# A change to a kernel

A Trainium2 kernel in raw Bass. Each change is traced through the code before it is run; then its result is given, and at the end why.

## The inputs

From the reference program:

~~~python
kernel_name = 'mk_perceiver_d1_seqx_r4_5efe26'
~~~

The reference program's inputs, by name, type and shape:

~~~text
x: float32 [1, 256, 512]
ctx_2048: float32 [1, 4096, 512]
mask_BxS2_bk0: bool [1, 4096]
L0_attn_w_qkv: float32 [512, 1536]
L0_attn_w_out: float32 [512, 512]
L0_attn_q_gain: float32 [16]
L0_ffn_gate_w: float32 [512, 64]
L0_ffn_gate_proj_w: float32 [64, 512, 192]
L0_ffn_up_proj_w: float32 [64, 512, 192]
L0_ffn_down_proj_w: float32 [64, 192, 512]
~~~

## The kernel

This version passes the check below. Parts that the changes do not touch are left out, as marked.

~~~python
import numpy as np
import concourse.bass as bass
from concourse import mybir
from contextlib import ExitStack
F32 = mybir.dt.float32
BF16 = mybir.dt.bfloat16
F32R = mybir.dt.float32r
I32 = mybir.dt.int32
U8 = mybir.dt.uint8
ALU = mybir.AluOpType
ACT = mybir.ActivationFunctionType
AX = mybir.AxisListType
P = 128
TOK, D = 256, 512
TH = TOK // P
DC = D // P
# ... lines 17 to 20 left out
HEADS, HD = 16, 32
HG = 4
EXP_N, TOPK, INTER = 64, 8, 192
TEAM = 4
TEAMS = EXP_N // TEAM
BLK = P // TEAM
RING = 4
LAPS = TEAMS // RING
EARLY = 3
FIXED = EARLY * TEAM
LATE = TEAMS - EARLY
AHEAD = 20000
MAIN_I = P
TAIL_I = INTER - MAIN_I
EPS_LN, EPS_UNIT = 1e-5, 1e-6
# ... lines 36 to 41 stand in the diff
    es = ExitStack()
    with es:
        def sb(name, shape, dt=F32):
            return es.enter_context(nc.sbuf_tensor(name, shape, dt))
        def sem(name):
            return es.enter_context(nc.semaphore(name))
        psum = es.enter_context(nc.psum_tensor("psum", [P, 8, 512], F32))
        bank = [psum[:, i, :] for i in range(8)]
        ident = sb("ident", [P, P])
        ident_b = sb("ident_b", [P, P], BF16)
        causal_b = sb("causal_b", [P, 3, P], BF16)
        order_row = sb("order_row", [EXP_N, EXP_N])
        order_col = sb("order_col", [EXP_N, 1])
        turn_row = sb("turn_row", [EXP_N, EXP_N])
        warm = sb("warm", [1, 1])
# ... lines 57 to 66 stand in the diff
        ones_f = sb("ones_f", [P, HD])
        later_b = sb("later_b", [P, TH, TOK], BF16)
        col_i = sb("col_i", [P, 1])
        row8 = sb("row8", [NG, NG])
        x_sb = sb("x_sb", [P, TH, D])
        xn = sb("xn", [P, TH, D])
        xnT = sb("xnT", [P, DC, TOK])
# ... lines 74 to 86 left out
        after = sb("after", [NG, 1])
        before = sb("before", [NG, 1])
        plan = sb("plan", [1, 16], I32)
        any_valid = sb("any_valid", [P, 1])
        GU_W = DC * INTER
        DOWN_AT = 2 * GU_W
        TAIL_AT = DOWN_AT + D
        SLOT_W = TAIL_AT + D // 2
        TEAM_W = TEAM * SLOT_W
        store = sb("store", [P, RING * TEAM_W + 7168])
        def carver(at, end):
            pos = [at]
            def carve(shape, dt=F32):
                n = int(np.prod(shape[1:])) * (4 if dt == F32 else 2) // 4
                assert pos[0] + n <= end, (pos, n, end)
                a = store[:, pos[0]:pos[0] + n]
                pos[0] += n
                if dt != F32:
                    a = a.bitcast(dt)
                names = "abcd"[:len(shape) - 1]
                if len(names) > 1:
                    a = a.rearrange(f"p ({' '.join(names)}) -> p {' '.join(names)}",
                                    **{k: v for k, v in zip(names[:-1], shape[1:])})
                return a
            return carve
        ring = [store[:, r * TEAM_W:(r + 1) * TEAM_W].rearrange("p (e n) -> p e n", e=TEAM) for r in range(RING)]
        LAST = EARLY * TEAM_W
        END = RING * TEAM_W + 7168
        carve = carver(LAST - TEAM_W, LAST)
# ... lines 116 to 118 left out
        carve = carver(LAST, END)
# ... lines 120 to 123 left out
        carve = carver(LAST + DC * 4 * D, END)
# ... lines 125 to 129 left out
        qkT = carve([P, HG, 2 * TOK])
        carve = carver(LAST, LAST + DC * 3 * D)
        s_probs = carve([P, 2, 4, 3 * P])
        s_probsT = carve([P, 3, 4, P])
        y_inv = carve([P, TOK])
        carve = carver(RING * TEAM_W, END)
        xparts = carve([P, TH, 3, DC, P], BF16)
        rest = carve([P, TH, DC, P])
# ... lines 138 to 141 left out
        size = carve([P, 1])
        turn = carve([P, EXP_N])
        chosen_b = carve([P, TH, EXP_N], BF16)
# ... lines 145 to 159 stand in the diff
        hid_twice = hid[:, P:].rearrange("p (r h) -> p r h", h=2)
        hidT = carve([P, 3, P])
        m_run = sb("m_run", [P, TH])
# ... lines 163 to 168 left out
        r_sum = sb("r_sum", [P, TH, 2])
        r_pair = sb("r_pair", [P, TH])
# ... lines 171 to 191 left out
        turns = sb("turns", [1, EXP_N], I32)
        cnt_i = sb("cnt_i", [1, TEAMS], I32)
        radix = sb("radix", [1, TEAMS])
        lane_radix = sb("lane_radix", [1, EXP_N])
# ... lines 196 to 202 stand in the diff
        s_gpc = sem("gpsimd_chain")
        s_dve = sem("dve_chain")
# ... lines 205 to 261 left out
        s_rw = sem("router_weights_ready")
# ... lines 263 to 266 left out
        s_tnp = sem("tables_in_turn_order_in_psum")
        s_tn = sem("tables_in_turn_order")
        s_warm = sem("silu_table_in")
        s_htt = sem("tails_of_hid_turned")
# ... lines 271 to 273 left out
        s_xp = sem("third_parts_ready")
        s_trn = sem("turn_table_ready")
        s_lst = sem("turn_lists_in_psum")
        s_cnt = sem("rounds_and_team_words_ready")
        s_pks = sem("packed_counts_ready")
        s_set = sem("presets_ready")
# ... lines 280 to 291 stand in the diff
        s_xg = sem("gathered_in_psum")
        s_xgc = sem("gathered_ready")
        s_w = [sem(f"weights_loaded_{r}") for r in range(RING)]
        s_gu = sem("gate_up_in_psum")
        s_si = sem("silu_ready")
        s_h = sem("hidden_ready")
        s_htp = sem("hiddenT_in_psum")
        s_ht = sem("hiddenT_ready")
        s_y = sem("expert_out_in_psum")
        s_ws = sem("slot_weight_ready")
        s_yh = sem("weighted_out_first_part")
        s_yl = sem("weighted_out_second_part")
# ... lines 304 to 309 left out
        class Chain:
            def __init__(self, eng, s, base=0):
                self.eng, self.s, self.base, self.n = eng, s, base, 0
            def step(self, ins, wait=True):
                self.n += 1
                ins.then_inc(self.s, 1)
                if wait:
                    self.wait()
            def wait(self):
# ... lines 319 to 321 left out
        def _(sp):
# ... lines 323 to 363 left out
            done = sp.alloc_register("sp_done")
            sp.reg_mov(done, 0)
            def reload(q, r):
                sp.reg_add(done, done, (sp.snap(left) & 7) + 1)
                sp.reg_mov(left, sp.snap(left) >> 3)
                team = team_of(word_of(q))
# ... lines 370 to 388 left out
        def rotate(eng, ch, h, src, dst, parts):
            cos = cs_sb[:, h, 0, :].unsqueeze(1).to_broadcast([P, HEADS // 2, HD // 2])
            sin = cs_sb[:, h, 1, :].unsqueeze(1).to_broadcast([P, HEADS // 2, HD // 2])
            pairs, out = (t.rearrange("p (a d) -> p a d", d=2 * HD) for t in (src, dst))
# ... lines 393 to 421 left out
        def _(pool):
# ... lines 423 to 430 left out
            pool.affine_select(out=later_b[:, :, :], in_=later_b[:, :, :], compare_op=ALU.is_gt, fill=0.0,
                               base=0, pattern=[[-P, TH], [1, TOK]], channel_multiplier=-1).then_inc(s_const, 1)
# ... lines 433 to 451 left out
            pairs = turn_row[:, FIXED:EXP_N - TEAM].rearrange("p (m k j) -> p m k j", k=2, j=TEAM)
# ... lines 453 to 457 left out
            pool.iota(slot_no[:, :, :], pattern=[[BLK, TOK // BLK], [1, BLK]], base=1, channel_multiplier=0,
                      allow_small_or_imprecise_dtypes=True).then_inc(s_tables, 1)
            pool.wait_ge(s_small, 32)
            for h in range(TH):
                pool.wait_ge(s_rawq, h + 1)
                if h:
                    pool.wait_ge(s_rotq, h)
                    ch.wait()
                rotate(pool, ch, h, qk_n[:, h, 0:D], qk_n[:, h, 0:D], rotq).then_inc(s_rotq, 1)
            pool.memset(place_T[:, :].bitcast(F32), 0.0).then_inc(s_mt, 1)
            pool.memset(y_parts[:, :, :].bitcast(F32), 0.0).then_inc(s_yl, 1)
            for q in range(TEAMS // 2):
                pool.memset(radix[:, q::TEAMS // 2], float(8 ** q)).then_inc(s_set, 1)
            for j in range(TEAM):
# ... lines 472 to 529 stand in the diff
            for h in range(TH):
                dve.memset(bank[4 + 2 * h], 0.0).then_inc(s_o, 1)
            ch.step(dve.memset(o_acc, 0.0), wait=False)
            ch.step(dve.memset(alpha[:, :], 0.0), wait=False)
            ch.step(dve.memset(l_run[:, :], 0.0), wait=False)
            ch.step(dve.memset(m_run[:, :], LOWEST), wait=False)
            dve.wait_ge(s_const, 4)
            ch.step(dve.tensor_copy(col_b[:, :], col_i[0:EXP_N, :]), wait=False)
            dve.wait_ge(s_mask, 16)
            dve.tensor_reduce(flag_b[:, :], mask_u8[:, :], AX.X, ALU.max).then_inc(s_flag, 1)
            dve.wait_ge(s_flag, 1)
            ch.step(dve.tensor_copy(flag[:, :], flag_b[:, :]), wait=False)
            ch.step(dve.tensor_scalar(bias8[:, :], mask_u8[:, :], 1.0, BIG, ALU.subtract, ALU.mult))
            dve.wait_ge(s_pos, 1)
            ch.step(dve.tensor_scalar(after[:, :], col_i[0:NG, :], bank[2][0:NG, 1:2], bank[2][0:NG, 0:1], ALU.add, ALU.subtract))
            ch.step(dve.tensor_scalar(before[:, :], bank[2][0:NG, 0:1], after[:, :], flag[:, :], ALU.subtract, ALU.mult))
            dve.tensor_scalar(pick_b[:, :], row8[:, :], after[:, :], before[:, :], ALU.subtract, ALU.is_equal).then_inc(s_pick, 1)
            ch.step(dve.tensor_scalar(pick[:, :], row8[:, :], after[:, :], before[:, :], ALU.subtract, ALU.is_equal), wait=False)
            ch.step(dve.tensor_scalar(any_valid[:, :], bank[2][:, 1:2], 1.0, None, ALU.min), wait=False)
            ch.step(dve.memset(plan[:, :], 0))
            half_n = plan[0:1, 15:16]
            ch.step(dve.tensor_scalar(half_n, bank[2][0:1, 1:2], 1.0, None, ALU.add))
# ... lines 552 to 560 left out
            for half in range(2):
                ch.step(dve.tensor_reduce(side[:, half:half + 1], ident[:, half::2], AX.X, ALU.add), wait=False)
            ch.step(dve.tensor_reduce(lane[:, :], ident[:, :].rearrange("p (e s) -> p e s", e=TEAM), AX.X, ALU.add), wait=False)
            for h in range(TH):
                ch.step(dve.tensor_scalar(tok_b[:, h:h + 1], col_i[:, :], float(h * P), None, ALU.add), wait=False)
            dve.wait_ge(s_plan, 1)
            n = dve.value_load(plan[0:1, 15:16], min_val=1, max_val=NG // 2)
            STEPS = 13
            with dve.Fori(0, n) as i:
                lc = Chain(dve, s_dvl, base=i * STEPS)
                for h in range(TH):
                    dve.wait_ge(s_o, 2 * i + h + 1)
                    dve.scalar_tensor_tensor(o_acc[:, h], o_acc[:, h], alpha[:, h:h + 1], bank[4 + 2 * h],
                                             ALU.mult, ALU.add).then_inc(s_oc, 1)
# ... lines 575 to 581 left out
                def first_max(h):
# ... lines 583 to 585 left out
                    lc.step(dve.tensor_tensor(m_low[:, hs], m_run[:, hs], m_grp[:, 0, hs], ALU.max), wait=False)
                def second_max(h):
# ... lines 588 to 591 left out
                    lc.step(dve.tensor_tensor(m_new[:, hs], m_low[:, hs], m_grp[:, 1, hs], ALU.max))
                    dve.tensor_tensor(m_diff[:, hs], m_run[:, hs], m_new[:, hs], ALU.subtract).then_inc(s_md, 1)
# ... lines 594 to 603 left out
                copy_probsT(1)
                dve.wait_ge(s_md, 2 * i + 2)
                lc.step(dve.tensor_copy(m_run[:, :], m_new[:, :]), wait=False)
                dve.wait_ge(s_al, 2 * i + 2)
                lc.step(dve.tensor_tensor(l_old[:, :], l_run[:, :], alpha[:, :], ALU.mult), wait=False)
                lc.step(dve.tensor_tensor(r_pair[:, :], r_sum[:, :, 0], r_sum[:, :, 1], ALU.add))
                lc.step(dve.tensor_tensor(l_run[:, :], l_old[:, :], r_pair[:, :], ALU.add))
                lc.step(dve.reciprocal(o_scale[:, :], l_run[:, :]))
                assert lc.n == STEPS, lc.n
            ch.step(dve.tensor_scalar(o_scale[:, :], o_scale[:, :], any_valid[:, :], None, ALU.mult))
            ch.step(dve.tensor_tensor(a_scale[:, :], alpha[:, :], o_scale[:, :], ALU.mult))
            for h in range(TH):
                ch.step(dve.scalar_tensor_tensor(x_sb[:, h], o_acc[:, h], a_scale[:, h:h + 1], x_sb[:, h],
                                                 ALU.mult, ALU.add), wait=False)
            ch.wait()
            for h in range(TH):
                dve.wait_ge(s_o, 2 * n + h + 1)
                dve.scalar_tensor_tensor(x_sb[:, h], bank[4 + 2 * h], o_scale[:, h:h + 1], x_sb[:, h],
                                         ALU.mult, ALU.add).then_inc(s_x1, 1)
# ... lines 623 to 627 left out
            for h in range(TH):
                dve.wait_ge(s_sq, 2 * h + 2)
                keys = qk_n[:, h, D:2 * D]
                ch.step(rotate(dve, ch, h, bank[3 * h + 1], keys, rotk), wait=False)
# ... lines 632 to 642 left out
                ch.step(dve.tensor_scalar(q_neg[:, h], head_r[:, h, 0:HEADS], -1.0, None, ALU.mult), wait=False)
# ... lines 644 to 646 left out
            def row_max(u):
# ... lines 648 to 651 left out
                ch.step(dve.tensor_reduce(top[:, 1, heads], psum[:, banks, 0:2 * P], AX.X, ALU.max), wait=False)
# ... lines 653 to 657 left out
            for g in range(HG):
# ... lines 659 to 666 left out
                if g + 1 < HG:
                    dve.wait_ge(s_pv, g + 1)
                    ch.step(dve.reciprocal(y_inv, bank[1][:, TOK:2 * TOK]))
                    dve.tensor_tensor(xnT[:, g, :], bank[1][:, 0:TOK], y_inv, ALU.mult).then_inc(s_yn, 1)
            halves = [slice(h * P, (h + 1) * P) for h in range(TH)]
            for h, half in enumerate(halves):
                dve.wait_ge(s_den, h + 1)
                ch.step(dve.reciprocal(y_inv[:, half], bank[2 + h][:, half]), wait=False)
            for h, half in enumerate(halves):
                dve.wait_ge(s_pv, HG + h)
                ch.wait()
# ... lines 678 to 693 left out
            ch.step(dve.tensor_reduce(rsum[:, :], rexp, AX.X, ALU.add))
            ch.step(dve.reciprocal(rsum[:, :], rsum[:, :]))
            dve.tensor_tensor(rw, rexp, rsum[:, :].unsqueeze(2).to_broadcast([P, TH, EXP_N]), ALU.mult).then_inc(s_rw, 1)
# ... lines 697 to 699 left out
            ch.step(dve.tensor_scalar(size_key[0:EXP_N], n_col, float(EXP_N), order_col[:, :], ALU.mult, ALU.add), wait=False)
            ch.step(dve.scalar_tensor_tensor(size_keys[0:EXP_N], n_row, float(EXP_N), order_row[:, :], ALU.mult, ALU.add), wait=False)
            ch.step(dve.tensor_copy(size[0:EXP_N], n_col))
            ch.step(dve.tensor_scalar(larger[0:EXP_N], size_keys[0:EXP_N], size_key[0:EXP_N], None, ALU.is_gt))
            ch.step(dve.tensor_reduce(place[0:EXP_N], larger[0:EXP_N], AX.X, ALU.add))
            dve.tensor_scalar(turn[0:EXP_N], turn_row[:, :], place[0:EXP_N], None, ALU.is_equal).then_inc(s_trn, 1)
            dve.wait_ge(s_rank, 1)
            dve.scalar_tensor_tensor(rank, bank[2][:, 0:TH * EXP_N].rearrange("p (h e) -> p h e", h=TH), 1.0,
                                     chosen_b, ALU.add, ALU.mult).then_inc(s_rk, 1)
# ... lines 709 to 719 stand in the diff
            ch.step(dve.tensor_scalar(cnt_i[:, :], cnt_i[:, :], BLK.bit_length() - 1, None, ALU.arith_shift_right))
# ... lines 721 to 748 stand in the diff
                                      bank[0][:, INTER + MAIN_I:2 * INTER].unsqueeze(2).to_broadcast([P, TAIL_I, 2]),
                                      ALU.mult).then_inc(s_h, 1)
                    dve.wait_ge(s_htp, v + 1)
                    dve.tensor_copy(hidT[:, 0], bank[1][:, 0:P]).then_inc(s_ht, 1)
# ... lines 753 to 766 stand in the diff
            dve.wait_ge(s_mm, 1)
            dve.tensor_copy(x_sb[:, 0], bank[4]).then_inc(s_fin, 1)
        @block.scalar
        def _(act):
# ... lines 771 to 773 left out
            act.activation(half_of_xnT(0), chunks(5), ACT.Copy).then_inc(s_xna, 1)
            act.wait_ge(s_plan, 1)
            n = act.value_load(plan[0:1, 15:16], min_val=1, max_val=NG)
            with act.Fori(0, n) as i:
                def copy_ctxT(j):
                    for c in (0, 2):
                        act.wait_ge(s_t, 2 * DC * i + DC * j + c + 1)
                        act.activation(ctxT[:, j, c], bank[c], ACT.Copy).then_inc(s_ta, 1)
                def exps(h):
                    act.wait_ge(s_nb, 2 * i + h + 1)
                    for j in range(2):
                        act.activation(probs[:, h, j], bank[4 + 2 * h + j], ACT.Exp, bias=nbias[:, h:h + 1], scale=XSCALE,
                                       accum_out=r_sum[:, h, j:j + 1]).then_inc(s_p, 1)
# ... lines 787 to 789 left out
                def copy_probsT(h):
                    act.wait_ge(s_pt, 4 * i + 2 * h + 1)
                    act.activation(probsT[:, h, 0], bank[2 * h].rearrange("p (k t) -> p k t", k=KC), ACT.Copy).then_inc(s_pta, 1)
# ... lines 793 to 801 left out
            act.activation(half_of_xnT(0), chunks(5), ACT.Copy).then_inc(s_xna, 1)
            for h in range(TH):
                act.wait_ge(s_qkv, 2 * h + 1)
                act.activation(qk_n[:, h, 0:D], bank[3 * h], ACT.Copy).then_inc(s_rawq, 1)
# ... lines 806 to 827 left out
            for g in range(HG):
                if g:
                    act.wait_ge(s_pv, g)
                for j in range(2):
                    act.wait_ge(s_spt, 3 * g + j + 1)
                    act.activation(s_probsT[:, j], bank[PT_BANKS[j]].rearrange("p (r t) -> p r t", r=4), ACT.Copy).then_inc(s_spa, 1)
# ... lines 834 to 836 left out
            def first_parts(h):
                act.wait_ge(s_xn, 2 * TH + h + 1)
                act.activation(xparts[:, h, 0], xn[:, h].rearrange("p (q c) -> p c q", c=DC), ACT.Copy).then_inc(s_xp1, 1)
            def second_parts(h):
                act.wait_ge(s_xr1, h + 1)
                act.activation(xparts[:, h, 1], rest[:, h], ACT.Copy).then_inc(s_xp2, 1)
            def copy_xnT(h):
                act.wait_ge(s_xnt, 2 * TH + h + 1)
                act.activation(half_of_xnT(h), chunks(6 + h), ACT.Copy).then_inc(s_xna, 1)
            first_parts(0)
            copy_xnT(0)
            act.activation(x_sb[:, 0], bank[4], ACT.Copy).then_inc(s_x2, 1)
# ... lines 849 to 855 left out
            def copy_gathered():
                act.activation(xs, bank[3].rearrange("p (c s) -> p c s", c=DC), ACT.Copy).then_inc(s_xgc, 1)
            act.wait_ge(s_flp, 2)
# ... lines 859 to 864 stand in the diff
            act.activation(warm[:, :], ntop[0:1, 0:1], ACT.Silu).then_inc(s_warm, 1)
            def rounds_of(q):
                count = act.value_load(rounds[0:1, bass.ds(q, 1)], min_val=1, max_val=TOK // BLK)
                with act.Fori(0, count):
# ... lines 869 to 884 stand in the diff
        @block.tensor
        def _(pe):
# ... lines 887 to 896 left out
            n = pe.value_load(plan[0:1, 15:16], min_val=1, max_val=NG // 2)
            pe.wait_ge(s_xna, 1)
            with pe.Fori(0, n) as i:
# ... lines 900 to 1009 left out
            for g in range(HG):
# ... lines 1011 to 1035 left out
                if g + 1 < HG:
                    weigh(bank[1], values, first_rows + second_rows)
                    weigh(bank[1][:, TOK:], ones, first_rows + second_rows).then_inc(s_pv, 1)
# ... lines 1039 to 1050 left out
                last.then_inc(s_op, 1)
            def keep_clock(b, times):
                for _ in range(times):
# ... lines 1054 to 1071 stand in the diff
                    if stop:
                        last.then_inc(s_mm, 1)
            pe.wait_ge(s_ch, 2)
            for dst, left, right in ((bank[3][0:EXP_N, EXP_N:2 * EXP_N], lambda h: ones_b[:, 0:EXP_N], lambda h: chosen_b[:, h]),
                                     (bank[3][0:EXP_N, 0:1], lambda h: chosen_b[:, h], lambda h: ones_b[:, 0:1])):
                for h in range(TH):
                    last = pe.matmul(dst, left(h), right(h), start=(h == 0), stop=(h == TH - 1))
# ... lines 1079 to 1088 left out
            def gather(chosen_slots):
                for c in range(DC):
                    for k, (part, h) in enumerate((part, h) for part in range(3) for h in range(TH)):
                        last = pe.matmul(bank[3][:, c * P:(c + 1) * P],
                                         xparts[:, h, part, c, :], chosen_slots[:, h * P:(h + 1) * P], start=(k == 0), stop=(k == 3 * TH - 1))
                last.then_inc(s_xg, 1)
            pe.wait_ge(s_rw, 1)
            flip(0)
            pe.wait_ge(s_trn, 1)
            pe.matmul(bank[1][0:1, 0:EXP_N], col_i[0:EXP_N, :], turn[0:EXP_N], start=True, stop=True)
            pe.matmul(bank[1][0:1, EXP_N:2 * EXP_N], size[0:EXP_N], turn[0:EXP_N], start=True, stop=True).then_inc(s_lst, 1)
            pe.wait_ge(s_rk, 1)
            flip(1)
            pe.wait_ge(s_xp, 2)
            pe.wait_ge(s_pk, 1)
            gather(picks)
            def row_numbers(slot):
                for h in range(TH):
                    last = pe.matmul(bank[7][:, 0:1], picks[:, bass.ds(slot * TOK + h * P, P)], tok_b[:, h:h + 1],
# ... lines 1108 to 1186 stand in the diff
            pe.wait_ge(s_yl, pe.snap(step) + 1)
            mix(1, stop=True)
_INS = ['x', 'ctx_2048', 'mask_BxS2_bk0', 'L0_attn_w_qkv', 'L0_attn_w_out', 'L0_attn_q_gain', 'L0_ffn_gate_w',
        'L0_ffn_gate_proj_w', 'L0_ffn_up_proj_w', 'L0_ffn_down_proj_w']
def kernel(**inputs):
# ... lines 1192 to 1197 left out
    for name in _INS:
        a = _np.ascontiguousarray(inputs[name])
        arrays[f"in_{name}_dram"] = a
        args.append(nc.dram_tensor(f"in_{name}_dram", a.shape, _mybir.dt.from_np(a.dtype), kind="ExternalInput").ap())
# ... lines 1202 to 1204 left out
    args.append(nc.dram_tensor("rope_dram", (TOK, 2, HD // 2), _mybir.dt.float32, kind="ExternalInput").ap())
    args.append(nc.dram_tensor("out_0_dram", (1, TOK, D), _mybir.dt.float32, kind="ExternalOutput").ap())
# ... lines 1207 to 1209 left out
~~~

## The check

Each version is built for the chip and then run in the instruction-level simulator with its race detector on. The run must end, and the outputs must be finite and agree with the reference within bounds. A version can fail by a data race, a semaphore race, a deadlock, NaN or inf, wrong values, a read of memory that it has not written, or a refusal by the build. The simulator fills memory that was never written with NaN and refuses most reads of bytes that still belong to an earlier tile. The race detector takes semaphore waits and drains, with what follows from them, as order. Queue order serves between TensorE's matmuls and transposes, except in the row-tile case below; on another engine it does not order a compute instruction's write after an earlier compute instruction's read, whatever the distance. It also counts as data races, when nothing orders them, two engines on one PSUM bank and 32-partition quadrant, reads included; two matmuls from different row tiles of one tiling mode into one bank and quadrant; and two Pool instructions in which different Q7 cores both read or both write the same 16 partitions, the cores being counted from each operand's start partition. A wait on an engine's compute instruction covers its earlier compute instructions. Most reads of SBUF or PSUM bytes last written under another tensor's name are refused, padding included.

## Change 1, to the kernel above

~~~diff
--- before.py
+++ after.py
@@ -36,6 +36,7 @@
 XSCALE = float(1.0 / np.sqrt(np.float32(D)))
 BIG = 1e30
 PICKS = 4
+SPILL = 5
 LOWEST = -3.0e38
 def perceiver(nc, x, ctxm, mask, w_qkv, w_out, q_gain, gate_w, gate_proj, up_proj, down_proj,
               rope_cs, out):
@@ -57,10 +58,11 @@
         side = sb("side", [P, 2])
         lane = sb("lane", [P, TEAM])
         zero = sb("zero", [P, 1])
-        ready = sb("ready", [P, 1])
+        ready = sb("ready", [P, 4])
         tok_b = sb("tok_b", [P, TH], BF16)
-        row_no = sb("row_no", [P, 1], I32)
+        row_no = sb("row_no", [P, 2], I32)
         least = sb("least", [1, TEAMS])
+        total = sb("total", [1, 1], I32)
         x_dram = nc.dram_tensor("x_normed_rows", (TOK, D), F32)
         slot_no = sb("slot_no", [P, TOK // BLK, BLK])
         ones_b = sb("ones_b", [P, P], BF16)
@@ -145,15 +147,15 @@
         rexp = carve([P, TH, EXP_N])
         rw_rank = carve([P, 2, TH, EXP_N])
         rw, rank = rw_rank[:, 0], rw_rank[:, 1]
-        turned = carve([P, 2, TH, EXP_N])
+        turned = carve([P, 2, TH, EXP_N + SPILL * TEAM])
         flipped = carve([P, 2, TH, P])
         picks = carve([P, PICKS * TOK], BF16)
         apart = carve([P, TH, TEAM, BLK])
         w_rest = carve([P, TH, EXP_N])
-        w_early = carve([P, TH, 3, FIXED], BF16)
-        w_late = carve([P, TH, 3, EXP_N], BF16)
+        w_parts = carve([P, TH, 3, EXP_N], BF16)
         w_lanes = carve([P, 3, TEAM])
-        x_rows = carve([P, D])
+        landing = rest.rearrange("p h c q -> p (h c q)")
+        x_rows = store[:, RING * TEAM_W:RING * TEAM_W + D]
         xs = carve([P, DC, P])
         silu = carve([P, INTER])
         hid = carve([P, 2 * P])
@@ -196,7 +198,7 @@
         spare = sb("spare", [1, EXP_N])
         packs = sb("packs", [1, 2], I32)
         team_word = sb("team_word", [1, TEAMS], I32)
-        rounds = sb("rounds", [1, TEAMS], I32)
+        rounds = sb("rounds", [1, TEAMS + SPILL], I32)
         s_x = sem("x_loaded")
         s_mask = sem("mask_loaded")
         s_const = sem("constants_ready")
@@ -280,12 +282,14 @@
         s_rk = sem("rank_table_ready")
         s_ap = sem("rank_less_slot_ready")
         s_pk = sem("pick_written")
-        s_pk1 = sem("second_pick_written")
         s_idp = sem("row_numbers_in_psum")
         s_idx = sem("row_numbers_ready")
+        s_rdy = sem("row_numbers_seen")
+        s_des = sem("row_numbers_taken")
         s_xd = sem("normed_rows_stored")
-        s_rdy = sem("row_numbers_seen")
-        s_gat = sem("rows_gathered")
+        s_gat = [sem("rows_gathered_even"), sem("rows_gathered_odd")]
+        s_land = sem("rows_landed")
+        s_row = sem("rows_moved")
         s_wp = sem("weight_parts_ready")
         s_mtp = sem("place_and_weights_in_psum")
         s_mt = sem("place_ready")
@@ -472,58 +476,72 @@
                 pool.memset(lane_radix[:, j::TEAM], float(EXP_N ** j)).then_inc(s_set, 1)
             pool.memset(least[:, 0:1], float(BLK)).then_inc(s_set, 1)
             pool.memset(least[:, 1:], 0.0).then_inc(s_set, 1)
+            pool.memset(rounds[:, TEAMS:], 1).then_inc(s_set, 1)
             ch.step(pool.memset(zero[:, :], 0.0))
+            pool.memset(ready[:, :], 0.0).then_inc(s_row, 2)
             for h in range(TH):
                 pool.wait_ge(s_xp1, h + 1)
                 pool.tensor_tensor(rest[:, h], xn[:, h].rearrange("p (q c) -> p c q", c=DC),
                                    xparts[:, h, 0], ALU.subtract).then_inc(s_xr1, 1)
                 pool.wait_ge(s_xp2, h + 1)
                 pool.tensor_tensor(xparts[:, h, 2], rest[:, h], xparts[:, h, 1], ALU.subtract).then_inc(s_xp, 1)
-            def weight_parts(src, dst, columns):
-                part = w_rest[:, :, 0:columns]
-                zeros = zero[:, :].unsqueeze(2).to_broadcast([P, TH, columns])
-                ch.step(pool.tensor_tensor(dst[:, :, 0], src, zeros, ALU.subtract))
-                ch.step(pool.tensor_tensor(part, src, dst[:, :, 0], ALU.subtract))
-                ch.step(pool.tensor_tensor(dst[:, :, 1], part, zeros, ALU.subtract))
-                pool.tensor_tensor(dst[:, :, 2], part, dst[:, :, 1], ALU.subtract).then_inc(s_wp, 1)
+            ch.step(pool.memset(turned[:, :, :, EXP_N:], 0.0))
+            def fetch(u, b):
+                pool.tensor_tensor(ready[:, b:b + 1], zero[:, :], zero[:, :], ALU.subtract).then_inc(s_rdy, 1)
+                pool.indirect_dma_start(landing[:, b * D:(b + 1) * D], None, x_dram[:, :],
+                                        bass.IndirectOffsetOnAxis(ap=row_no[:, b:b + 1], axis=0), engine_sem=s_des).then_inc(s_gat[b], 16)
+            pool.wait_ge(s_xp, 2)
+            pool.wait_ge(s_xd, 32)
+            pool.wait_ge(s_idx, 1)
+            fetch(1, 1)
             pool.wait_ge(s_tables, 11)
-            pool.wait_ge(s_rw, 1)
-            weight_parts(rw[:, :, 0:FIXED], w_early, FIXED)
-            pool.wait_ge(s_xd, 32)
-            pool.wait_ge(s_rk, 1)
             pool.wait_ge(s_cnt, 1)
-            step = pool.alloc_register("pool_step")
-            pool.reg_mov(step, 1)
-            def differences(ranks, slots):
-                return pool.tensor_tensor(apart, ranks.unsqueeze(3).to_broadcast([P, TH, TEAM, BLK]),
-                                          slots.unsqueeze(1).to_broadcast([P, TH, TEAM, BLK]), ALU.subtract).then_inc(s_ap, 1)
-            def fetch_rows(u):
-                pool.wait_ge(s_idx, u)
-                pool.wait_ge(s_xg, u)
-                pool.tensor_tensor(ready[:, :], zero[:, :], zero[:, :], ALU.subtract).then_inc(s_rdy, 1)
-                pool.indirect_dma_start(x_rows, None, x_dram[:, :], bass.IndirectOffsetOnAxis(ap=row_no[:, :], axis=0)).then_inc(s_gat, 16)
-            def rounds_of(q, ranks, first=0):
+            team, part = pool.alloc_register("pool_team"), pool.alloc_register("pool_part")
+            pool.reg_mov(team, 0)
+            pool.reg_mov(part, 1)
+            wrap = pool.alloc_register("pool_wrap")
+            def next_round():
+                q, r = pool.snap(team, min_val=0, max_val=TEAMS + SPILL - 1), pool.snap(part, min_val=0, max_val=TOK // BLK - 1)
                 count = pool.value_load(rounds[0:1, bass.ds(q, 1)], min_val=1, max_val=TOK // BLK)
-                with pool.Fori(first, count) as r:
-                    u = pool.snap(step)
-                    pool.wait_ge(s_pk, u)
-                    differences(ranks[:, :, bass.ds(q * TEAM, TEAM)], slot_no[:, bass.ds(r, 1), :])
-                    fetch_rows(u)
-                    pool.reg_add(step, step, 1)
-            rounds_of(0, rank, first=1)
-            with pool.Fori(1, EARLY) as q:
-                rounds_of(q, rank)
+                pool.reg_mov(wrap, (r + (TOK // BLK + 1) - count) >> 3)
+                w = pool.snap(wrap, min_val=0, max_val=1)
+                pool.reg_add(team, team, w)
+                pool.reg_mov(part, (r + 1) & (7 - w * 7))
+            def differences(u):
+                q = pool.snap(team, min_val=0, max_val=TEAMS + SPILL - 1)
+                r = pool.snap(part, min_val=0, max_val=TOK // BLK - 1)
+                pool.wait_ge(s_pk, u)
+                ranks = turned[:, 1, :, bass.ds(q * TEAM, TEAM)]
+                pool.tensor_tensor(apart, ranks.unsqueeze(3).to_broadcast([P, TH, TEAM, BLK]),
+                                   slot_no[:, bass.ds(r, 1), :].unsqueeze(1).to_broadcast([P, TH, TEAM, BLK]),
+                                   ALU.subtract).then_inc(s_ap, 1)
+            next_round()
             pool.wait_ge(s_tn, 1)
-            weight_parts(turned[:, 0], w_late, EXP_N)
-            with pool.Fori(EARLY, TEAMS) as q:
-                rounds_of(q, turned[:, 1])
-            final = turned[:, 1, :, EXP_N - TEAM:], slot_no[:, 0:1, :]
-            u = pool.snap(step)
-            pool.wait_ge(s_pk, u)
-            differences(*final)
-            fetch_rows(u)
-            pool.wait_ge(s_pk, u + 1)
-            differences(*final)
+            differences(2)
+            next_round()
+            differences(3)
+            part1 = w_rest
+            zeros = zero[:, :].unsqueeze(2).to_broadcast([P, TH, EXP_N])
+            weights = turned[:, 0, :, 0:EXP_N]
+            ch.step(pool.tensor_tensor(w_parts[:, :, 0], weights, zeros, ALU.subtract))
+            ch.step(pool.tensor_tensor(part1, weights, w_parts[:, :, 0], ALU.subtract))
+            ch.step(pool.tensor_tensor(w_parts[:, :, 1], part1, zeros, ALU.subtract))
+            pool.tensor_tensor(w_parts[:, :, 2], part1, w_parts[:, :, 1], ALU.subtract).then_inc(s_wp, 1)
+            n = pool.value_load(total[0:1, 0:1], min_val=TEAMS + 1, max_val=TEAMS * TOK // BLK)
+            pairs = pool.alloc_register("pool_pairs")
+            pool.reg_mov(pairs, (n + 1) >> 1)
+            with pool.Fori(0, pool.snap(pairs, min_val=1, max_val=TEAMS * TOK // BLK)) as i:
+                for b in range(2):
+                    u = i * 2 + (2 + b)
+                    pool.wait_ge(s_idx, u)
+                    pool.wait_ge(s_row, u)
+                    fetch(u, b)
+                    pool.wait_ge(s_gat[1 - b], i * 16 + 16)
+                    pool.tensor_tensor(ready[:, 2 + b:3 + b], zero[:, :], zero[:, :], ALU.subtract).then_inc(s_land, 1)
+                    next_round()
+                    differences(u + 2)
+            pool.wait_ge(s_gat[1], pool.snap(pairs) * 16 + 16)
+            pool.tensor_tensor(ready[:, 2:3], zero[:, :], zero[:, :], ALU.subtract).then_inc(s_land, 1)
         @block.vector
         def _(dve):
             ch = Chain(dve, s_dve)
@@ -709,11 +727,11 @@
             dve.wait_ge(s_rk, 1)
             def pick_of(slot):
                 return picks[:, slot * TOK:(slot + 1) * TOK].rearrange("p (h e s) -> p h e s", h=TH, e=TEAM)
-            for u, done in ((0, s_pk), (1, s_pk1)):
+            for u in range(2):
                 dve.tensor_tensor(pick_of(u), rank[:, :, 0:TEAM].unsqueeze(3).to_broadcast([P, TH, TEAM, BLK]),
-                                  slot_no[:, u:u + 1, :].unsqueeze(1).to_broadcast([P, TH, TEAM, BLK]), ALU.is_equal).then_inc(done, 1)
+                                  slot_no[:, u:u + 1, :].unsqueeze(1).to_broadcast([P, TH, TEAM, BLK]), ALU.is_equal).then_inc(s_pk, 1)
             dve.wait_ge(s_lst, 1)
-            dve.wait_ge(s_set, TEAMS // 2 + TEAM + 2)
+            dve.wait_ge(s_set, TEAMS // 2 + TEAM + 3)
             lists = bank[1][0:1, 0:2 * EXP_N]
             ch.step(dve.tensor_reduce(cnt_i[:, :], lists[:, EXP_N:].rearrange("p (q e) -> p q e", e=TEAM), AX.X, ALU.max))
             ch.step(dve.scalar_tensor_tensor(cnt_i[:, :], cnt_i[:, :], -1.0, least[:, :], ALU.add, ALU.max))
@@ -721,28 +739,31 @@
             ch.step(dve.tensor_tensor(spare[:, 0:TEAMS], cnt_i[:, :], radix[:, :], ALU.mult))
             with nc.allow_low_precision(reason="whole numbers below 2**24"):
                 dve.tensor_reduce(packs[:, :], spare[:, 0:TEAMS].rearrange("p (w q) -> p w q", w=2), AX.X, ALU.add).then_inc(s_pks, 1)
-                dve.tensor_scalar(rounds[:, :], cnt_i[:, :], 1.0, None, ALU.add).then_inc(s_cnt, 1)
+                ch.step(dve.tensor_scalar(rounds[:, 0:TEAMS], cnt_i[:, :], 1.0, None, ALU.add))
+                dve.tensor_reduce(total[:, :], rounds[:, 0:TEAMS], AX.X, ALU.add).then_inc(s_cnt, 1)
                 dve.wait_ge(s_pks, 1)
                 ch.step(dve.tensor_tensor(spare[:, :], lists[:, 0:EXP_N], lane_radix[:, :], ALU.mult))
                 dve.tensor_reduce(team_word[:, :], spare[:, :].rearrange("p (q e) -> p q e", e=TEAM), AX.X, ALU.add).then_inc(s_cnt, 1)
-            def write_pick(slot):
+            def write_pick(slot, u):
+                dve.wait_ge(s_ap, u - 1)
                 dve.tensor_scalar(picks[:, bass.ds(slot * TOK, TOK)], apart.rearrange("p h e s -> p (h e s)"), 0.0, None,
                                   ALU.is_equal).then_inc(s_pk, 1)
-            def write_rows():
-                dve.tensor_copy(row_no[:, :], bank[7][:, 0:1]).then_inc(s_idx, 1)
-            dve.wait_ge(s_idp, 1)
-            write_rows()
+            def write_rows(column, u):
+                dve.wait_ge(s_idp, u)
+                dve.tensor_copy(row_no[:, bass.ds(column, 1)], bank[7][:, 0:1]).then_inc(s_idx, 1)
+            write_rows(1, 1)
             dve.wait_ge(s_cnt, 1)
-            dve.wait_ge(s_ap, 1)
-            write_pick(1)
+            write_pick(2, 2)
+            write_pick(3, 3)
+            write_rows(0, 2)
             step = dve.alloc_register("dve_step")
             dve.reg_mov(step, 0)
             with dve.Fori(0, TEAMS) as q:
                 count = dve.value_load(rounds[0:1, bass.ds(q, 1)], min_val=1, max_val=TOK // BLK)
                 with dve.Fori(0, count):
                     v = dve.snap(step)
-                    dve.wait_ge(s_ap, v + 2)
-                    write_pick((v + 2) & (PICKS - 1))
+                    dve.wait_ge(s_des, v + 1)
+                    write_rows((v + 1) & 1, v + 3)
                     dve.wait_ge(s_si, v + 1)
                     dve.tensor_tensor(hid[:, 0:MAIN_I], silu[:, 0:MAIN_I], bank[0][:, INTER:INTER + MAIN_I], ALU.mult)
                     dve.tensor_tensor(hid_twice, silu[:, MAIN_I:].unsqueeze(2).to_broadcast([P, TAIL_I, 2]),
@@ -753,14 +774,13 @@
                     for half in range(2):
                         last = dve.tensor_scalar(hidT[:, 1 + half], bank[1][:, P:2 * P], side[:, half:half + 1], None, ALU.mult)
                     last.then_inc(s_htt, 1)
-                    dve.wait_ge(s_idp, v + 2)
-                    write_rows()
                     dve.wait_ge(s_mtp, v + 1)
                     lc = Chain(dve, s_dvw, base=v)
                     lc.step(dve.tensor_tensor(w_lanes, bank[2][:, TOK:TOK + 3 * TEAM].rearrange("p (n e) -> p n e", n=3),
                                               lane[:, :].unsqueeze(1).to_broadcast([P, 3, TEAM]), ALU.mult))
                     dve.tensor_reduce(w_slot[:, :], w_lanes.rearrange("p n e -> p (n e)"), AX.X, ALU.add).then_inc(s_ws, 1)
                     dve.tensor_scalar(place_T[:, :], bank[2][:, 0:TOK], 0.0, None, ALU.not_equal).then_inc(s_mt, 1)
+                    write_pick(v & (PICKS - 1), v + 4)
                     dve.wait_ge(s_yh, v + 1)
                     dve.scalar_tensor_tensor(y_parts[:, 1], bank[6], w_slot[:, :], y_parts[:, 0], ALU.mult, ALU.subtract).then_inc(s_yl, 1)
                     dve.reg_add(step, step, 1)
@@ -859,6 +879,8 @@
             act.activation(flipped[0:EXP_N], bank[7][0:EXP_N, :].rearrange("p (a h t) -> p a h t", a=2, h=TH), ACT.Copy).then_inc(s_flc, 1)
             act.wait_ge(s_xg, 1)
             copy_gathered()
+            act.wait_ge(s_tnp, 1)
+            act.activation(turned[:, :, :, 0:EXP_N], bank[6][:, 0:4 * EXP_N].rearrange("p (a h e) -> p a h e", a=2, h=TH), ACT.Copy).then_inc(s_tn, 1)
             act.wait_ge(s_cnt, 1)
             step = act.alloc_register("act_step")
             act.reg_mov(step, 0)
@@ -869,16 +891,15 @@
                     v = act.snap(step)
                     act.wait_ge(s_gu, v + 1)
                     act.activation(silu, bank[0][:, 0:INTER], ACT.Silu).then_inc(s_si, 1)
+                    act.wait_ge(s_land, v + 1)
+                    act.activation(x_rows, landing[:, bass.ds(((v + 1) & 1) * D, D)], ACT.Copy).then_inc(s_row, 1)
                     act.wait_ge(s_xg, v + 2)
                     copy_gathered()
                     act.wait_ge(s_y, v + 1)
                     act.wait_ge(s_ws, v + 1)
                     act.activation(y_parts[:, 0], bank[6], ACT.Copy, scale=w_slot[:, :]).then_inc(s_yh, 1)
                     act.reg_add(step, step, 1)
-            rounds_of(0)
-            act.wait_ge(s_tnp, 1)
-            act.activation(turned, bank[7][:, 0:4 * EXP_N].rearrange("p (a h e) -> p a h e", a=2, h=TH), ACT.Copy).then_inc(s_tn, 1)
-            with act.Fori(1, TEAMS) as q:
+            with act.Fori(0, TEAMS) as q:
                 rounds_of(q)
             act.wait_ge(s_mm, 2)
             act.activation(x_sb[:, 1], bank[5], ACT.Copy).then_inc(s_fin2, 1)
@@ -1054,18 +1075,19 @@
                     pe.matmul(bank[b], later_b[:, 0, 0:P], later_b.rearrange("p h t -> p (h t)"), start=True, stop=True)
             pe.wait_ge(s_gw, 16)
             for h in range(TH):
+                keep_clock(3, 3)
                 pe.wait_ge(s_xn, 2 * TH + h + 1)
                 transpose_half(pe, 6 + h, h)
+                keep_clock(3, 3)
                 pe.wait_ge(s_xna, TH + h + 1)
                 for c in range(DC):
                     last = pe.matmul(bank[h][:, 0:EXP_N], xnT[:, c, h * P:(h + 1) * P], gate_sb[:, c, :],
                                      start=(c == 0), stop=(c == DC - 1))
                 last.then_inc(s_lg, 1)
-                if h == 0:
-                    keep_clock(3, 4)
             pe.wait_ge(s_x2, 2)
             for h in range(TH):
                 residual(h)
+            keep_clock(3, 3)
             def mix(part, stop=False):
                 for h in range(TH):
                     last = pe.matmul(bank[4 + h], place_T[:, h * P:(h + 1) * P], y_parts[:, part], start=False, stop=stop)
@@ -1108,79 +1130,81 @@
                                      start=(h == 0), stop=(h == TH - 1))
                 last.then_inc(s_idp, 1)
             pe.wait_ge(s_flc, 1)
-            pe.wait_ge(s_pk1, 1)
+            pe.wait_ge(s_pk, 2)
             row_numbers(1)
-            pe.wait_ge(s_wp, 1)
+            for a in range(2):
+                for h in range(TH):
+                    at = (a * TH + h) * EXP_N
+                    last = pe.matmul(bank[6][:, at:at + EXP_N], flipped[0:EXP_N, a, h], turn[0:EXP_N], start=True, stop=True)
+            last.then_inc(s_tnp, 1)
             pe.wait_ge(s_pks, 1)
             def counts_word(w):
                 return pe.value_load(packs[0:1, w:w + 1], min_val=0, max_val=8 ** (TEAMS // 2) - 1)
-            packed = [counts_word(0)]
+            packed = [counts_word(0), counts_word(1)]
             team_count = pe.alloc_register("pe_team_count")
             step = pe.alloc_register("pe_step")
             pe.reg_mov(step, 0)
-            def team_rounds(q, r, loads):
+            def team_rounds(q, r, loads, first=0):
                 word, at = divmod(q, TEAMS // 2)
                 pe.reg_mov(team_count, ((packed[word] >> (3 * at)) & 7) + 1)
                 count = pe.snap(team_count, min_val=1, max_val=TOK // BLK)
                 pe.wait_ge(s_w[r], 16 * 4 * TEAM * loads)
-                with pe.Fori(0, count):
-                    v = pe.snap(step)
-                    pe.wait_ge(s_xgc, v + 1)
-                    for c in range(DC):
-                        for e in range(TEAM):
-                            quarter = slice(e * BLK, (e + 1) * BLK)
-                            w = ring[r][:, e, 0:DOWN_AT].rearrange("p (g c n) -> p g c n", g=2, c=DC)
-                            last = pe.matmul(bank[0][quarter, 0:2 * INTER], xs[:, c, quarter], w[:, :, c, :],
-                                             start=(c == 0), stop=(c == DC - 1))
-                    last.then_inc(s_gu, 1)
-                    pe.wait_ge(s_yl, v + 1)
-                    pe.wait_ge(s_mt, v + 1)
-                    mix(0)
-                    mix(1)
-                    weights = w_early[:, :, :, q * TEAM:(q + 1) * TEAM] if q < EARLY else w_late[:, :, :, q * TEAM:(q + 1) * TEAM]
-                    pe.wait_ge(s_pk, v + 1)
-                    for h in range(TH):
-                        pe.matmul(bank[2][:, h * P:(h + 1) * P], picks[:, bass.ds((v & (PICKS - 1)) * TOK + h * P, P)], ident_b[:, :],
-                                  start=True, stop=True)
-                    for h in range(TH):
-                        last = pe.matmul(bank[2][:, TOK:TOK + 3 * TEAM], picks[:, bass.ds((v & (PICKS - 1)) * TOK + h * P, P)],
-                                         weights[:, h], start=(h == 0), stop=(h == TH - 1))
-                    last.then_inc(s_mtp, 1)
-                    pe.wait_ge(s_h, v + 1)
-                    for k in range(2):
-                        last = pe.transpose(bank[1][:, k * P:(k + 1) * P], hid[:, k * P:(k + 1) * P], ident[:, :])
-                    last.then_inc(s_htp, 1)
-                    pe.wait_ge(s_gat, (v + 1) * 16)
-                    for c in range(DC):
-                        last = pe.transpose(bank[3][:, c * P:(c + 1) * P], x_rows[:, bass.ds((v & 1) * 0 + c, P, step=DC)], ident[:, :])
-                    last.then_inc(s_xg, 1)
-                    pe.wait_ge(s_pk, v + 3)
-                    pe.wait_ge(s_idx, v + 1)
-                    if q == 1:
-                        pe.wait_ge(s_tn, 1)
-                    row_numbers((v + 2) & (PICKS - 1))
-                    pe.wait_ge(s_ht, v + 1)
-                    for k, (cols, at) in enumerate(((slice(0, D), DOWN_AT), (slice(0, D // 2), TAIL_AT), (slice(D // 2, D), TAIL_AT))):
-                        if k == 1:
-                            pe.wait_ge(s_htt, v + 1)
-                        for e in range(TEAM):
-                            quarter = slice(e * BLK, (e + 1) * BLK)
-                            last = pe.matmul(bank[6][quarter, cols], hidT[:, k, quarter],
-                                             ring[r][:, e, at:at + cols.stop - cols.start], start=(k == 0), stop=(k == 2))
-                    last.then_inc(s_y, 1)
+                with pe.Fori(first, count):
+                    one_round(q, r, pe.snap(step))
                     pe.reg_add(step, step, 1)
-            team_rounds(0, 0, 1)
-            packed.append(counts_word(1))
-            pe.wait_ge(s_idx, pe.snap(step) + 1)
-            for a in range(2):
+            def one_round(q, r, v, first=False):
+                pe.wait_ge(s_xgc, v + 1)
+                for c in range(DC):
+                    for e in range(TEAM):
+                        quarter = slice(e * BLK, (e + 1) * BLK)
+                        w = ring[r][:, e, 0:DOWN_AT].rearrange("p (g c n) -> p g c n", g=2, c=DC)
+                        last = pe.matmul(bank[0][quarter, 0:2 * INTER], xs[:, c, quarter], w[:, :, c, :],
+                                         start=(c == 0), stop=(c == DC - 1))
+                last.then_inc(s_gu, 1)
+                if first:
+                    pe.wait_ge(s_pk, 3)
+                    pe.wait_ge(s_idx, 1)
+                    row_numbers(2)
+                pe.wait_ge(s_pk, v + 4)
+                pe.wait_ge(s_idx, v + 2)
+                row_numbers((v + 3) & (PICKS - 1))
+                pe.wait_ge(s_yl, v + 1)
+                pe.wait_ge(s_mt, v + 1)
+                mix(0)
+                mix(1)
+                pe.wait_ge(s_h, v + 1)
+                for k in range(2):
+                    last = pe.transpose(bank[1][:, k * P:(k + 1) * P], hid[:, k * P:(k + 1) * P], ident[:, :])
+                last.then_inc(s_htp, 1)
+                if first:
+                    pe.wait_ge(s_wp, 1)
+                    pe.wait_ge(s_tn, 1)
+                slot = (v & (PICKS - 1)) * TOK
                 for h in range(TH):
-                    at = (a * TH + h) * EXP_N
-                    last = pe.matmul(bank[7][:, at:at + EXP_N], flipped[0:EXP_N, a, h], turn[0:EXP_N], start=True, stop=True)
-            last.then_inc(s_tnp, 1)
-            for q in range(1, TEAMS):
-                if q == EARLY:
-                    pe.wait_ge(s_wp, 2)
-                team_rounds(q, q % RING, q // RING + 1)
+                    pe.matmul(bank[2][:, h * P:(h + 1) * P], picks[:, bass.ds(slot + h * P, P)], ident_b[:, :],
+                              start=True, stop=True)
+                for h in range(TH):
+                    last = pe.matmul(bank[2][:, TOK:TOK + 3 * TEAM], picks[:, bass.ds(slot + h * P, P)],
+                                     w_parts[:, h, :, q * TEAM:(q + 1) * TEAM], start=(h == 0), stop=(h == TH - 1))
+                last.then_inc(s_mtp, 1)
+                pe.wait_ge(s_ht, v + 1)
+                for k, (cols, at) in enumerate(((slice(0, D), DOWN_AT), (slice(0, D // 2), TAIL_AT), (slice(D // 2, D), TAIL_AT))):
+                    if k == 1:
+                        pe.wait_ge(s_row, v + 3)
+                        for c in range(DC):
+                            last = pe.transpose(bank[3][:, c * P:(c + 1) * P], x_rows[:, c::DC], ident[:, :])
+                        last.then_inc(s_xg, 1)
+                        pe.wait_ge(s_htt, v + 1)
+                    for e in range(TEAM):
+                        quarter = slice(e * BLK, (e + 1) * BLK)
+                        last = pe.matmul(bank[6][quarter, cols], hidT[:, k, quarter],
+                                         ring[r][:, e, at:at + cols.stop - cols.start], start=(k == 0), stop=(k == 2))
+                last.then_inc(s_y, 1)
+            pe.wait_ge(s_w[0], 16 * 4 * TEAM)
+            one_round(0, 0, 0, first=True)
+            pe.reg_add(step, step, 1)
+            for q in range(TEAMS):
+                team_rounds(q, q % RING, q // RING + 1, first=int(q == 0))
             pe.wait_ge(s_yh, pe.snap(step))
             pe.wait_ge(s_mt, pe.snap(step) + 1)
             mix(0)
~~~

### Trace

1. Hunks in order:
   - `SPILL = 5`. `ready` becomes [P,4] and `row_no` [P,2]. `total` is new, and `rounds` grows to 21.
   - `turned` grows to 84 columns, and `w_parts` replaces `w_early`/`w_late`. `landing` aliases `rest`. `x_rows` aliases the first 512 words past the ring.
   - Semaphores: `s_pk1` goes. `s_des`, `s_land`, `s_row` and a pair `s_gat` come in.
   - Pool: two fetch buffers, and a team/part walk over all rounds.
   - DVE: `total`, plus new places for `write_pick` and `write_rows`.
   - ACT: the `turned` copy now comes from bank 6, and a row move is added per round.
   - PE: more `keep_clock` on bank 3, the turned matmuls in bank 6, `one_round` reordered.

2. Space. `turned` is 336 words against 256. `w_parts` is 192 against 36+192. The carved `x_rows` (512) is gone. The carve shrinks by 468 words; elsewhere growth is some tens of bytes.

3. Do the aliases destroy live data?
   - `xparts` is 1536 words at `RING * TEAM_W`, so `x_rows` covers h=0, parts 0 and 1. Its last reader is `gather(picks)`, which sets `s_xg` 1. ACT waits `s_xg` 1 before its loop, so its first write to `x_rows` is later. Pool's reads of `xparts` precede `s_xp`, which PE awaited before the gather.
   - `rest` is 1024 words. ACT's read of it precedes `s_xp2`, and Pool's own reads precede `s_xp`. Pool waits `s_xp` 2 before `fetch(1, 1)`.
   - All of these are slices of `store`, so the tensor name does not change.

4. The walk on Pool starts at team 0, part 1.
   - `least[:, 0]` = 32 forces at least two rounds for team 0, so DVE's fixed picks 0 and 1 are right.
   - wrap = (r+9-count)>>3. With count 2, r=1 it is 8>>3=1, so team becomes 1 and part is &0. With count 3, r=1 it is 7>>3=0, so part is 2&7. With r=7, count 8 it is 1.

5. Does the walk leave its tables? Call the sum `n`.
   - If n is odd, pairs=(n+1)/2, the last fetch is u=n+2 and the last difference is index n+4. Round n is team 16, so n+4 is team 20: columns 80 to 83 of 84, and 21 entries in `rounds`.
   - The spill columns are zeroed and `slot_no` starts at 1, so spilled picks are all zero and fetch row 0.
   - `s_set` counts 8+4+2+1=15, which equals `TEAMS // 2 + TEAM + 3`. DVE's wait therefore covers the `rounds` spill, and `s_cnt` carries it back to Pool.
   - `rounds` is a chained step before `total`, and `total` raises `s_cnt`. The first count therefore covers both.

6. Landing buffers.
   - The memset gives `s_row` 2. ACT's round v makes it v+3.
   - `fetch(2,0)` passes at 2. `fetch(3,1)` needs 3, which is round 0's move out of landing[1]. In general fetch u reuses the half of fetch u-2, moved in round u-3, which gives `s_row`=u.
   - ACT's first increment follows `s_land`, which Pool raised after its memset, so the two sources of `s_row` are ordered.

7. DMA counts. With i=0,b=0 Pool waits `s_gat[1]` 16, which is fetch 1. With b=1 it waits `s_gat[0]` 16, which is fetch 2. Fetch 3 on `s_gat[1]` is issued only after the former wait. The Trainium skill's DMA page warns that two transfers in flight on one semaphore can fill each other's count; the parity split leaves only one per semaphore. `s_land` reaches v+1 exactly when fetch v+1 has landed, and the final increment makes it 2*pairs+1, at least n+1.

8. Can `row_no` be overwritten while being used? `write_rows((v + 1) & 1, v + 3)` replaces the indices of fetch v+1. DVE waits `s_des` v+1, raised by `engine_sem=s_des` on that indirect DMA. The Trainium skill says a Q7 pair generates these descriptors, but it does not say what `engine_sem` covers. As named, it marks the indices as taken. The printed code closes the order to that extent.

9. Picks and `apart`.
   - Difference u waits `s_pk` u, so pick u-1 has read `apart`.
   - Pick v+4 goes to slot v&3 after `s_mtp` v+1, PE's last read of pick v; its `row_numbers` came rounds earlier.
   - `s_ap` after difference u is u-1, which is what `write_pick` awaits.

10. Is there a cycle at the start?
    - PE: `row_numbers(1)`, then bank 6, `s_tnp`. ACT: `s_tn`. Pool: difference 2. DVE: pick 2 (`s_pk` 3). Pool: difference 3, then weight parts. DVE: pick 3 (`s_pk` 4).
    - PE round 0: after gate/up, `row_numbers(2)`. DVE writes column 0 (`s_idx` 2). PE `row_numbers(3)` meets DVE's `s_idp` 3, and `s_des` 1 came from fetch 1. `s_wp` needs only Pool. No cycle.

11. Middle trip, v=5.
    - PE needs `s_pk` 9 and `s_idx` 7, both from DVE round 4.
    - ACT needs `s_land` 6. Pool reaches it after issuing fetch 7, which needs `s_idx` 7 and `s_row` 7, both from round 4.
    - PE's `s_row` 8 is ACT's move in round 5. DVE's pick 9 needs `s_ap` 8, difference 9, which needs `s_pk` 9. All are reachable.

12. Last trip, n odd. Fetch n+2 needs `s_idx` n+2 (2+n increments) and `s_row` n+2 (2+n). Difference n+4 needs `s_pk` n+4 (4+n). Each limit is met exactly. With n even the demands are one lower.

13. PSUM.
    - Bank 6 turned matmuls follow `s_xna`, after ACT's copy of the transposes. PE waits `s_tn` before expert output goes there.
    - Bank 3 transposes in round v come after `s_xgc` v+1, so the old copy is done. They sit inside bank 6's groups but clear bits only in bank 3.
    - Bank 7 is rewritten after `s_idx` v+2. Bank 2 is rewritten after `s_mt`.
    - The added `keep_clock(3, 3)` calls come after attention and before the counts in bank 3. The last printed earlier reader is DVE's reciprocal of `bank[2 + h]`, which feeds the output projection; PE's wait there is in left-out lines. `s_xn` and `s_lg` do not involve bank 3.

14. Do teams 0 to 2 in `turned` match `rank`? `rounds[0]` already came from the turned lists while `rank[:, 0:TEAM]` served team 0, and `FIXED` columns are excluded from the permutation. The setting of the order tables is left out, but this agrees with identity there.

15. `x_rows` reuse. ACT's write in round v follows `s_gu` v+1, and PE issued and completed round v-1's transposes before that. `ready` is rewritten only after waits that descend from its earlier writes (`s_xp`, `s_row`, `s_pk`).

16. No printed line yields a race, a cycle or an unwritten read. The riskiest access is DVE's overwrite of `row_no`, closed by `dve.wait_ge(s_des, v + 1)`; next is `landing` reuse, closed by `pool.wait_ge(s_row, u)`. The forecast is a pass, with the remaining doubt on `engine_sem` and the unseen wait for bank 3.

Verdict before the run: it passes the check (chance of passing: 77 in 100).

### Result

The version failed with a data race.

~~~text
RaceCondition: Single-core race (core 0)
WRITE(row_no) without proper synchronization with prior op READ(row_no) that updates rows_gathered_odd to 16, but this WRITE only waited on rows_gathered_odd >= 0.
Prior Instruction I-1544 :  PL DMACopy out=[dt.float32@store_set+38912:[[44032, 128], [1, 512]]] in=[dt.float32@x_normed_rows_set:[[512, 256], [1, 512]], dt.int32@row_no_set+1:[[2, 128], [1, 1]], R[Pool_last_index_1542]] queue=qPoolDynamic mode=Copy oob_is_err=True cce_op=AluOpType.bypass single_packet=False ant_dge_precooked=False  update:S[rows_gathered_odd]+=16 update:S[row_numbers_taken]++1
Current Instruction I-2433 : DVE TensorCopy out=[dt.int32@row_no_set:R[DVE_tmp_2438][[2, 128], [1, 1]]] in=[dt.float32@psum_set+3584:[[4096, 128], [1, 1]]]  update:S[row_numbers_ready]++1
~~~

## Trying a fix

The prior read, I-1544, is the Pool gather of `row_no` column 1 (`row_no_set+1`), which takes `rows_gathered_odd` to 16: it is `fetch(1, 1)`. The current write, I-2433, is DVE's copy into a register-held column, so it is the loop's `write_rows((v + 1) & 1, v + 3)`; at v=0 that is column 1. Before it DVE waited only for `s_des` 1, the `engine_sem` increment, which the detector does not take as the end of the gather's read, hence "only waited on rows_gathered_odd >= 0". The change's `dve.wait_ge(s_des, v + 1)` set it off, and column 0 has the same slip at v=1. A repair must order the write after completion of fetch v+1. `s_land` v+1 already does so for both parities, since Pool raises it after the full gather count; two `s_gat` waits would need parity arithmetic.

~~~diff
--- before.py
+++ after.py
@@ -286,5 +286,4 @@
         s_idx = sem("row_numbers_ready")
         s_rdy = sem("row_numbers_seen")
-        s_des = sem("row_numbers_taken")
         s_xd = sem("normed_rows_stored")
         s_gat = [sem("rows_gathered_even"), sem("rows_gathered_odd")]
@@ -490,5 +489,5 @@
                 pool.tensor_tensor(ready[:, b:b + 1], zero[:, :], zero[:, :], ALU.subtract).then_inc(s_rdy, 1)
                 pool.indirect_dma_start(landing[:, b * D:(b + 1) * D], None, x_dram[:, :],
-                                        bass.IndirectOffsetOnAxis(ap=row_no[:, b:b + 1], axis=0), engine_sem=s_des).then_inc(s_gat[b], 16)
+                                        bass.IndirectOffsetOnAxis(ap=row_no[:, b:b + 1], axis=0)).then_inc(s_gat[b], 16)
             pool.wait_ge(s_xp, 2)
             pool.wait_ge(s_xd, 32)
@@ -763,5 +762,5 @@
                 with dve.Fori(0, count):
                     v = dve.snap(step)
-                    dve.wait_ge(s_des, v + 1)
+                    dve.wait_ge(s_land, v + 1)
                     write_rows((v + 1) & 1, v + 3)
                     dve.wait_ge(s_si, v + 1)
~~~

`s_land` v+1 follows the completed fetch v+1, the last reader of the column. The new risk is a cycle: Pool raises it after issuing fetch v+2, which needs `s_idx` v+2, `s_row` v+2 and, through difference v+3, `s_pk` v+3. All come from round v-1 or the prologue, so none waits for DVE's round v. The last round needs `s_land` n, below the final 2*pairs+1. A fault hidden behind the first race remains possible. Chance of passing: 82 in 100.

The patched version passed the check.

The run confirms that the `s_land` wait closes the race and that the waits are met; the patched version was not run on a chip. The patch cures the fault. It gives up rewriting a column before its gather has landed. By the printed waits, this wait and the `write_rows` call behind it could also stand together later in the round, after `last.then_inc(s_htt, 1)`. One correction to the forecast: "All come from round v-1 or the prologue" is false of `s_pk` v+3, which is reached in round v-2. One correction to the diagnosis: DVE did not wait only for `s_des` 1 before the write, because `write_rows` also waits for `s_idp` 3; the gather's completion stands behind neither wait.

## Why change 1 failed

The deciding rule comes from the message: an indirect DMA's read of its indices counts as finished at its completion increment, not at the `engine_sem` increment. The Trainium skill's DMA page agrees that the ordering an author has is the completion semaphore. Before the change, PE's `pe.wait_ge(s_gat, (v + 1) * 16)` came ahead of the row numbers that DVE awaited. The code does not settle whether a chip has consumed the indices by the earlier increment, so harm there is unclear.

The trace in hindsight. Step 8 reached the right access and then closed it wrongly: "As named, it marks the indices as taken. The printed code closes the order to that extent." The semaphore's name stood in for a guarantee, although the step had left open what `engine_sem` covers. Step 16 rested on the same line.

The diff showed the loss. The change kept a wait on `s_idp`, now inside `write_rows`, but removed PE's wait on `s_gat` from the path behind it, and the trace never listed that loss. Following `s_idp` 3 back through `one_round` at v=0 would have found no `s_gat` or `s_land` 1 before the write to column 1. The other doubt, bank 3 under `keep_clock`, was unfounded in this check: the patched version leaves those calls alone and passes.

To carry over. When a change lets an index buffer be rewritten on a signal other than the indirect DMA's completion increment, trace the rewrite back to that completion semaphore. List the removed waits that used to carry it; a semaphore named "taken" is no evidence that the DMA's read has ended.
